# A change to a kernel

A Trainium2 kernel in raw Bass. Each change is traced through the code before it is run; then its result is given, and at the end why.

## The inputs

From the reference program:

~~~python
kernel_name = 'mk_prb_d1_jaxref_r8_327a07'
_drawn_inputs = setup_inputs
def setup_inputs(seed: int=0):
    np.random.seed(seed)
    _w = jnp.asarray
    def _L0_attn_setup():
        import jax, jax.numpy as jnp
        import numpy as np
        D = 128
        K_LOW1 = D // 4
        K_LOW2 = D // 4
        def mix_precision_matmul(x, w):
            d = x.shape[-1]
            w1 = w[:K_LOW1]
            wh = w[K_LOW1:d - K_LOW2]
            w2 = w[d - K_LOW2:]
            y1 = jnp.matmul(x[..., :K_LOW1].astype(jnp.float16), w1.astype(jnp.float16)).astype(jnp.float32)
            yh = jnp.matmul(x[..., K_LOW1:d - K_LOW2], wh)
            y2 = jnp.matmul(x[..., d - K_LOW2:].astype(jnp.float16), w2.astype(jnp.float16)).astype(jnp.float32)
            return y1 + yh + y2
        key = jax.random.key(seed)
        k1, k2, k3, k4 = jax.random.split(key, 4)
        B, N, d = (8, 256, D)
        x = jax.random.normal(k1, (B, N, d), dtype=jnp.float32)
        weight_qkv = jax.random.normal(k2, (d, 3 * d), dtype=jnp.float32) * d ** (-0.5)
        out_w = jax.random.normal(k3, (d, d), dtype=jnp.float32) * d ** (-0.5)
        out_b = jax.random.normal(k4, (d,), dtype=jnp.float32) * 0.01
        return {'x': x, 'weight_qkv': weight_qkv, 'out_w': out_w, 'out_b': out_b}
    _L0_attn_in = _L0_attn_setup()
    def _L0_ffn_setup():
        import jax, jax.numpy as jnp
        import numpy as np
        B, T = (2, 256)
        D_MODEL, D_HIDDEN = (128, 256)
        N_EXPERTS, TOP_K = (8, 2)
        N_TOKENS = B * T
        CAPACITY = 2 * N_TOKENS * TOP_K // N_EXPERTS
        key = jax.random.key(seed)
        k_x, k_rw, k_w, k_v, k_o = jax.random.split(key, 5)
        x = jax.random.normal(k_x, (B, T, D_MODEL), jnp.float32)
        router_w = jax.random.normal(k_rw, (N_EXPERTS, D_MODEL), jnp.float32) * D_MODEL ** (-0.5)
        router_b = jnp.zeros((N_EXPERTS,), jnp.float32)
        W = jax.random.normal(k_w, (N_EXPERTS, D_MODEL, D_HIDDEN), jnp.float32) * D_MODEL ** (-0.5)
        V = jax.random.normal(k_v, (N_EXPERTS, D_MODEL, D_HIDDEN), jnp.float32) * D_MODEL ** (-0.5)
        W_out = jax.random.normal(k_o, (N_EXPERTS, D_HIDDEN, D_MODEL), jnp.float32) * D_HIDDEN ** (-0.5)
        return {'x': x, 'router_w': router_w, 'router_b': router_b, 'W': W, 'V': V, 'W_out': W_out}
    _L0_ffn_in = _L0_ffn_setup()
    _d = {'L0_attn_x': _L0_attn_in['x'], 'L0_attn_weight_qkv': _L0_attn_in['weight_qkv'], 'L0_attn_out_w': _L0_attn_in['out_w'], 'L0_attn_out_b': _L0_attn_in['out_b'], 'L0_ffn_router_w': _L0_ffn_in['router_w'], 'L0_ffn_router_b': _L0_ffn_in['router_b'], 'L0_ffn_W': _L0_ffn_in['W'], 'L0_ffn_V': _L0_ffn_in['V'], 'L0_ffn_W_out': _L0_ffn_in['W_out']}
    _x0 = _d['L0_attn_x']
    _d['L0_attn_x'] = jax.random.normal(jax.random.fold_in(jax.random.key(seed), 1), (4, 1024, 128), dtype=_x0.dtype)
    del _x0
    return _d
def setup_inputs(seed=0):
    import zlib
    import numpy as np
    out = dict(_drawn_inputs(seed))
    spreads = {'L0_ffn_router_b': (0.0, 0.1)}
    factors = {'L0_attn_out_b': 5.679}
    for name, (base, spread) in spreads.items():
        noise = np.random.default_rng([zlib.crc32(name.encode()), seed]).standard_normal(out[name].shape)
        drawn = base * np.exp(spread * noise) if base else spread * noise
        out[name] = jnp.asarray(drawn.astype(out[name].dtype))
    for name, factor in factors.items():
        out[name] = (out[name] * factor).astype(out[name].dtype)
    return out
~~~

## The kernel

This version passes the check below. Parts that the changes do not touch are left out, as marked.

~~~python
from contextlib import ExitStack
import concourse.bass as bass
from concourse import mybir
F32 = mybir.dt.float32
F16 = mybir.dt.float16
I32 = mybir.dt.int32
ALU = mybir.AluOpType
ACT = mybir.ActivationFunctionType
AX = mybir.AxisListType.X
P = 128
EPS = 1e-5
HI, LO = 0, 1
W_SCALE = 64.0
BIG = 3.0e38
STEPS = 4
def block_kernel(nc, x, w_qkv, out_wT, out_b, router_wT, router_b, w_in, v_in, w_out, out):
    B, T, D = x.shape
    N = B * T
    NT = N // P
    BT = T // P
    E, _, H = w_in.shape
    HB = H // P
    CAP = 2 * 512 * 2 // E
    CB = CAP // P
    NS = E * CB
    LOW = D // 4
    G = 4
    NG = NT // G
    ITS = NT // STEPS
    GC = G * P
    RC = 2 * P + 2
    assert D == P and HB == 2 and CB == 2 and BT == 8 and B == 4
    Q_EVAC = 4.0 / (float(D) ** 0.5 * W_SCALE)
    K_EVAC = 1.0 / (4.0 * W_SCALE)
    V_EVAC = 1.0 / W_SCALE
    xg_dram = nc.dram_tensor("xn_hi_lo", (N, 2 * D), F16, kind="Internal").ap()
    sum_dram = nc.dram_tensor("x_bias_experts", (N + CAP, D), F32, kind="Internal").ap()
    with ExitStack() as ctx:
        def sb(name, shape, dt=F32):
            return ctx.enter_context(nc.sbuf_tensor(name, shape, dt))
        def psum(name, shape):
            return ctx.enter_context(nc.psum_tensor(name, shape, F32))
        def sem(name):
            return ctx.enter_context(nc.semaphore(name))
        psS = psum("psS", [P, 2, 2, 512])
        psT = psum("psT", [P, 2, 512])
        psO = psum("psO", [P, 512])
# ... lines 48 to 51 left out
        xT = sb("xT", [P, 2, N], F16)
        qT = sb("qT", [P, 2, N], F16)
        kT = sb("kT", [P, 2, N], F16)
        vp = sb("vp", [P, NT, 2, D], F16)
        attn = sb("attn", [P, NT, D])
        vT = attn[:].rearrange("p n d -> p (n d)").bitcast(F16).rearrange("p (s n) -> p s n", s=2)
        shared = sb("shared", [P, 4096])
        wv_in = shared[:].rearrange("p (e h) -> p e h", e=E)
        half = NS * D
# ... lines 61 to 63 left out
        wo_in = sb("wo_in", [P, E, HB * D])
        wo = sb("wo", [P, 2, E, HB * D], F16)
        pT = sb("pT", [P, 2, 2, T], F16)
        qkv_in = sb("qkv_in", [P, 3 * D])
        w_all = sb("w_all", [P, 3 * D], F16)
        w_mid = sb("w_mid", [P, 2, 3 * D], F16)
        owT_in = sb("owT_in", [P, D])
        owT = sb("owT", [P, 2, D], F16)
        rw_in = sb("rw_in", [P, E])
        rw = sb("rw", [P, 2, E], F16)
# ... lines 74 to 76 left out
        ident16 = sb("ident16", [P, P], F16)
# ... lines 78 to 108 left out
        row_src = sb("row_src", [NT, E, RC], F16)
# ... lines 110 to 124 left out
        def after_xT(k, size, dt=F16):
            return xT_flat[:, k * HB * CAP:k * HB * CAP + size].bitcast(dt) if dt != F16 else \
                xT_flat[:, k * HB * CAP:k * HB * CAP + size]
        HC = HB * CAP
# ... lines 129 to 134 left out
        small_in, w_in_s, wo_in_s = sem("small_in"), sem("w_in"), sem("wo_in")
        zeroed, consts_i, consts = sem("zeroed"), sem("consts_i"), sem("consts")
        stat_s, var_s, std_s, rstd_s, xn_s = sem("stat"), sem("var"), sem("std"), sem("rstd"), sem("xn")
        x_hi, x_lo = sem("x_hi"), sem("x_lo")
        xb_s, xb_out, xg_out = sem("xb"), sem("xb_out"), sem("xg_out")
        small_w = sem("small_w")
        wv_hi, wv_lo, wo_hi, wo_lo, w_up = sem("wv_hi"), sem("wv_lo"), sem("wo_hi"), sem("wo_lo"), sem("w_up")
        xT_ps, xT_s = sem("xT_ps"), sem("xT")
        scores_r = sem("router_scores")
# ... lines 144 to 147 left out
        unit_ps, unit_hi, unit_lo = sem("unit_ps"), sem("unit_hi"), sem("unit_lo")
# ... lines 149 to 160 left out
        XT_CREDIT, UNIT_CREDIT, PV_CREDIT, O_CREDIT, ROW_CREDIT, USED_CREDIT, Y_CREDIT = 2, 4, 1, 1, 1, 4, 1
# ... lines 162 to 167 left out
        def _(sp):
            for b in range(B):
                sp.dma_start(x_sb[:, b * BT:(b + 1) * BT, :], x_t[:, b * BT:(b + 1) * BT, :]).then_inc(x_in[b], 16)
            for b in range(B):
                sp.wait_ge(x_lo, 2 * (b + 1))
                sp.dma_start(xg_t[:, b * BT:(b + 1) * BT, :], xhl[:, b * BT:(b + 1) * BT, :]).then_inc(xg_out, 16)
            for b in range(B):
                sp.wait_ge(xb_s, b + 1)
                sp.dma_start(sum_t[:, b * BT:(b + 1) * BT, :], x_sb[:, b * BT:(b + 1) * BT, :]).then_inc(xb_out, 16)
            sp.dma_start(sum_t[:, NT:NT + CB, :], x_sb[:, 0:CB, :]).then_inc(xb_out, 16)
            sp.wait_ge(added, 16 * NS)
            m = (ITS - 1) * STEPS
            sp.dma_start(x_sb[:, 0:m, :], sum_t[:, 0:m, :]).then_inc(sum_in[0], 16)
            sp.dma_start(x_sb[:, m:NT, :], sum_t[:, m:NT, :]).then_inc(sum_in[1], 16)
            for it in range(ITS - 1):
                t = it * STEPS
                sp.wait_ge(final, it + 1)
                sp.dma_start(out_t[:, t:t + STEPS, :], attn[:, t:t + STEPS, :]).then_inc(out_s, 16)
            for s in range(STEPS):
                t = m + s
                sp.wait_ge(o_done, t + 1 + O_CREDIT)
                sp.dma_start(out_t[:, t, :], attn[:, t, :]).then_inc(out_s, 16)
            sp.wait_ge(out_s, 16 * (ITS - 1 + STEPS))
            sp.wait_ge(xg_out, 16 * B)
        @block.scalar
        def _(act):
# ... lines 194 to 203 left out
            def std_of(b):
                act.wait_ge(var_s, b + 1)
                act.activation(std[:, b * BT:(b + 1) * BT], mv[:, b * BT:(b + 1) * BT, 1], ACT.Sqrt).then_inc(std_s, 1)
            def x_high(b):
                for h in range(2):
                    t = b * BT + h * G
                    act.wait_ge(xn_s, b + 1)
                    act.activation(xhl[:, t:t + G, 0:D], probs[:, b % 2, h * GC:(h + 1) * GC].rearrange(
                        "p (n d) -> p n d", n=G), ACT.Copy).then_inc(x_hi, 1)
            def turned(b):
                for h in range(2):
                    g = 2 * b + h
                    act.wait_ge(xT_ps, g + 1)
                    act.activation(xT[:, :, g * GC:(g + 1) * GC], psT[:, h, :].bitcast(F16).rearrange(
                        "p (s c) -> p s c", s=2), ACT.Copy).then_inc(xT_s, 1)
            std_of(0)
            act.wait_ge(small_in, 80)
            act.activation(w_all[:], qkv_in[:], ACT.Copy, scale=W_SCALE).then_inc(small_w, 1)
            act.activation(owT[:, HI, :], owT_in[:], ACT.Copy, scale=W_SCALE).then_inc(small_w, 1)
            act.activation(rw[:, HI, :], rw_in[:], ACT.Copy, scale=W_SCALE).then_inc(small_w, 1)
            std_of(1)
            x_high(0)
            std_of(2)
            x_high(1)
            turned(0)
            std_of(3)
            x_high(2)
            turned(1)
            x_high(3)
            turned(2)
            turned(3)
            act.preload_act_table(ACT.Exp)
            act.wait_ge(gap_s, 1)
            act.activation(egap[:], gap[:], ACT.Exp).then_inc(egap_s, 1)
            def unit_high(bank, dst, scale):
                act.activation(dst, bank, ACT.Copy, scale=scale).then_inc(unit_hi, 1)
            with act.Fori(0, B) as b:
                for c in range(4):
                    act.wait_ge(unit_ps, 4 * b + c + 1)
                    at = bass.ds((2 * b + c // 2) * GC, GC)
                    dst, scale = (vT[:, HI, at], V_EVAC) if c % 2 == 0 else (kT[:, HI, at], K_EVAC)
                    unit_high(psS[:, c // 2, c % 2, :], dst, scale)
            act.wait_ge(gates_ps, 1)
            act.activation(row_src[:, 0:4, P:2 * P], psO[0:NT, :].rearrange("p (e t) -> p e t", e=4), ACT.Copy).then_inc(row_hi, 1)
            act.activation(row_src[:, 4:8, P:2 * P], psM[0:NT, :].rearrange("p (e t) -> p e t", e=4), ACT.Copy).then_inc(row_hi, 1)
            with act.Fori(0, B) as b:
                for c in range(4):
                    act.wait_ge(unit_ps, 4 * b + c + 1 + 4 * B)
                    g = 2 * b + c // 2
                    if c % 2 == 0:
                        unit_high(psS[:, c // 2, 0, :], qT[:, HI, bass.ds(g * GC, GC)], Q_EVAC)
                    else:
                        unit_high(psS[:, c // 2, 1, :].rearrange("p (n d) -> p n d", n=G), vp[:, bass.ds(g * G, G), HI, :], V_EVAC)
            def exp_of(i, par):
                act.wait_ge(max_done, i + 1)
                act.activation(probs[:, par % 2, :], psS[:, par % 2].rearrange("p a c -> p (a c)"), ACT.Exp,
                               bias=neg_max[:, par % 4:par % 4 + 1],
                               accum_out=row_sum[:, par % 4:par % 4 + 1]).then_inc(exp_done, 1)
            def probs_high(i, par):
                for h in range(2):
                    act.wait_ge(pt_ready, 2 * i + h + 1)
                    if h == 0:
                        act.wait_ge(pv_done, i - 1 + PV_CREDIT)
                    act.activation(pT[:, par % 2, HI, h * 512:(h + 1) * 512], psT[:, h, :], ACT.Copy).then_inc(hi_done, 1)
            def row_out(e, s, j):
                u = 2 * e + j
                act.wait_ge(row_ps, u + 1)
                act.wait_ge(row_used, u + 1 - 4 + USED_CREDIT)
                act.activation(row[:, (2 * s + j) % 4, :], psM[:, 0:RC], ACT.Copy).then_inc(row_sb, 1)
            def tanh_of(e):
                act.wait_ge(b_ps, e + 1)
                act.activation(tanh_b, psM[:], ACT.Tanh, scale=0.5 / W_SCALE).then_inc(tanh_s, 1)
            def hid_high(e, q):
                act.wait_ge(hid_s, e + 1)
                act.activation(hidT[:, q, HI, :], hid[:, q, :], ACT.Copy).then_inc(hid_hi, 1)
            def y_out(e):
                act.wait_ge(y_ps, e + 1)
                for j in range(CB):
                    ins = act.activation(y_sb[:, bass.ds(2 * e + j, 1), :].rearrange("p a d -> p (a d)"),
                                         psM[:, j * D:(j + 1) * D], ACT.Copy,
                                         scale=slot_ws[:, bass.ds(2 * e + j, 1)])
                ins.then_inc(y_s, 1)
            def steps(it, lists=False, experts=False, last=False):
                for s in range(STEPS):
                    i = it * STEPS + s
                    e0 = 2 * (it - 2)
                    if lists:
                        row_out(4 * it + s, s, 0)
                    if experts and s in (1, 2):
                        tanh_of(e0 + s - 1)
                    if not last or s < STEPS - 1:
                        probs_high(i + 1, s + 1)
                    if experts and s == 3:
                        y_out(e0)
                        hid_high(e0 + 1, 1)
                    if not last or s < STEPS - 2:
                        exp_of(i + 2, s + 2)
                    if lists:
                        row_out(4 * it + s, s, 1)
                    if experts and s == 2:
                        hid_high(e0, 0)
                    if experts and s == 3:
                        y_out(e0 + 1)
# ... lines 307 to 320 left out
            steps(7, last=True)
        @block.vector
        def _(dve):
            dve.memset(w_mid[:], 0.0).then_inc(zeroed, 1)
            dve.memset(neg_max[:], 0.0).then_inc(xT_s, XT_CREDIT)
            dve.memset(row_sum[:], 0.0).then_inc(unit_lo, UNIT_CREDIT)
            dve.memset(inv_sum[:], 0.0).then_inc(pv_done, PV_CREDIT)
            dve.memset(count[:], 0.0).then_inc(o_done, O_CREDIT)
            dve.memset(aux[:], 0.0).then_inc(row_sb, ROW_CREDIT)
            dve.memset(slot_w[:], 0.0).then_inc(row_used, USED_CREDIT)
            dve.memset(unused[:], 0.0).then_inc(y_s, Y_CREDIT)
            def stats_of(b):
                dve.wait_ge(x_in[b], 16)
                for t in range(b * BT, (b + 1) * BT):
                    ins = dve.bn_stats(stats[:, t, :], x_sb[:, t, :])
                ins.then_inc(stat_s, 1)
                dve.wait_ge(stat_s, 2 * b + 1)
                for t in range(b * BT, (b + 1) * BT):
                    ins = dve.bn_aggr(mv[:, t, :], stats[:, t, :])
                ins.then_inc(stat_s, 1)
                dve.wait_ge(stat_s, 2 * b + 2)
                v = mv[:, b * BT:(b + 1) * BT, 1]
                dve.tensor_scalar(v, v, EPS, None, ALU.add).then_inc(var_s, 1)
            def normalise(b):
                dve.wait_ge(std_s, b + 1)
                dve.reciprocal(rstd[:, b * BT:(b + 1) * BT], std[:, b * BT:(b + 1) * BT]).then_inc(rstd_s, 1)
                dve.wait_ge(rstd_s, b + 1)
                if b >= 2:
                    dve.wait_ge(x_lo, 2 * (b - 1))
                for k in range(BT):
                    t = b * BT + k
                    ins = dve.tensor_scalar(probs[:, b % 2, k * D:(k + 1) * D], x_sb[:, t, :], mv[:, t, 0:1],
                                            rstd[:, t:t + 1], ALU.subtract, ALU.mult)
                ins.then_inc(xn_s, 1)
            stats_of(0)
            stats_of(1)
            normalise(0)
            stats_of(2)
            normalise(1)
            dve.wait_ge(consts_i, 4)
            dve.tensor_copy(slot_row[:], slot_i[0:NT, :])
            dve.tensor_copy(slot_col[:], slot_col_i[:])
            dve.tensor_scalar(slot_next[:], slot_col_i[:], 1.0, None, ALU.add)
            dve.tensor_scalar(slot_dump[:], slot_col_i[:], float(N - P), None, ALU.add)
            dve.tensor_copy(rank[:], rank_i[:])
            for e in range(E):
                ins = dve.tensor_copy(row_src[:, e, 2 * P:RC], tile_i[:])
            ins.then_inc(consts, 1)
            dve.wait_ge(small_w, 3)
            dve.wait_ge(zeroed, 1)
            for m0 in (LOW, 2 * LOW):
                mid = slice(m0, m0 + LOW)
                dve.tensor_copy(w_mid[mid, HI, :], w_all[mid, :]).then_inc(small_w, 1)
                dve.scalar_tensor_tensor(out=w_mid[mid, LO, :], in0=qkv_in[mid, :], scalar=W_SCALE, in1=w_all[mid, :],
                                         op0=ALU.mult, op1=ALU.subtract).then_inc(small_w, 1)
            dve.scalar_tensor_tensor(out=owT[:, LO, :], in0=owT_in[:], scalar=W_SCALE, in1=owT[:, HI, :],
                                     op0=ALU.mult, op1=ALU.subtract).then_inc(small_w, 1)
            dve.scalar_tensor_tensor(out=rw[:, LO, :], in0=rw_in[:], scalar=W_SCALE, in1=rw[:, HI, :],
                                     op0=ALU.mult, op1=ALU.subtract).then_inc(small_w, 1)
            stats_of(3)
            normalise(2)
            normalise(3)
            n = [0]
            def then(ins):
                n[0] += 1
                ins.then_inc(route, 1)
                dve.wait_ge(route, n[0])
            def over_e(a):
                return a[:].unsqueeze(2).to_broadcast([P, NT, E])
# ... lines 390 to 412 left out
            then(dve.tensor_tensor(first, first, over_e(gate1), ALU.mult))
            then(dve.tensor_tensor(second, second, over_e(gate2), ALU.mult))
            dve.tensor_tensor(ta[:], first, second, ALU.add).then_inc(plan_in, 1)
            def unit_low(bank, hi, lo, scale, done):
                dve.wait_ge(unit_hi, done)
                dve.scalar_tensor_tensor(out=lo, in0=bank, scalar=scale, in1=hi, op0=ALU.mult,
                                         op1=ALU.subtract).then_inc(unit_lo, 1)
            with dve.Fori(0, B) as b:
                for c in range(4):
                    at = bass.ds((2 * b + c // 2) * GC, GC)
                    dst, scale = (vT, V_EVAC) if c % 2 == 0 else (kT, K_EVAC)
                    unit_low(psS[:, c // 2, c % 2, :], dst[:, HI, at], dst[:, LO, at], scale, 4 * b + c + 1)
            dve.wait_ge(counts_ps, 1)
            counts = psT[0:NT].rearrange("p a (e t) -> p (a e) t", e=4)
            dve.tensor_copy(tot[:], counts[:, :, P - 1]).then_inc(tot_s, 1)
            dve.wait_ge(row_hi, 2)
            dve.tensor_tensor(row_lo[:, 0:4, :], psO[0:NT, :].rearrange("p (e t) -> p e t", e=4),
                              row_src[:, 0:4, P:2 * P], ALU.subtract).then_inc(row_lo_s, 1)
            dve.tensor_tensor(row_lo[:, 4:8, :], psM[0:NT, :].rearrange("p (e t) -> p e t", e=4),
                              row_src[:, 4:8, P:2 * P], ALU.subtract).then_inc(row_lo_s, 1)
            dve.wait_ge(start_ps, 1)
            dve.tensor_copy(start[:], psO[0:NT, 0:E])
            dve.wait_ge(tot_s, 1)
            then(dve.tensor_tensor(end[:], psO[0:NT, 0:E], tot[:], ALU.add))
            for e in range(E):
                dve.tensor_scalar(row_src[:, e, 0:P], counts[:, e, :], start[:, e:e + 1], 2.0 * CAP, ALU.add, ALU.min)
                ins = dve.tensor_scalar(before_end[:, e, :], slot_row[:], end[:, e:e + 1], None, ALU.is_lt)
            then(ins)
            for e in range(E):
                ins = dve.scalar_tensor_tensor(out=in_tile[:, e, :], in0=slot_row[:], scalar=start[:, e:e + 1],
                                               in1=before_end[:, e, :], op0=ALU.is_ge, op1=ALU.mult)
            ins.then_inc(plan_s, 1)
            with dve.Fori(0, B) as b:
                for c in range(4):
                    g = 2 * b + c // 2
                    if c % 2 == 0:
                        at = bass.ds(g * GC, GC)
                        unit_low(psS[:, c // 2, 0, :], qT[:, HI, at], qT[:, LO, at], Q_EVAC, 4 * b + c + 1 + 4 * B)
                    else:
                        at = bass.ds(g * G, G)
                        unit_low(psS[:, c // 2, 1, :].rearrange("p (n d) -> p n d", n=G), vp[:, at, HI, :],
                                 vp[:, at, LO, :], V_EVAC, 4 * b + c + 1 + 4 * B)
            def max_of(i, par):
                dve.wait_ge(s_ready, i + 1)
                dve.tensor_reduce(neg_max[:, par % 4:par % 4 + 1], psS[:, par % 2].rearrange("p a c -> p (a c)"),
                                  AX, ALU.max, negate=True).then_inc(max_done, 1)
            def probs_low(i, par):
                for h in range(2):
                    cols = slice(h * 512, (h + 1) * 512)
                    dve.wait_ge(hi_done, 2 * i + h + 1)
                    dve.tensor_tensor(pT[:, par % 2, LO, cols], psT[:, h, :], pT[:, par % 2, HI, cols],
                                      ALU.subtract).then_inc(lo_done, 1)
# ... lines 465 to 487 left out
            def gate_of(e):
                dve.wait_ge(tanh_s, e + 1)
                dve.scalar_tensor_tensor(out=silu, in0=tanh_b, scalar=1.0, in1=psM[:], op0=ALU.add,
                                         op1=ALU.mult).then_inc(silu_s, 1)
            def hidden_of(e, q):
                dve.wait_ge(a_ps, e + 1)
                dve.wait_ge(silu_s, e + 1)
                dve.scalar_tensor_tensor(out=hid[:, q, :], in0=psM[:], scalar=0.5 / (W_SCALE * W_SCALE), in1=silu,
                                         op0=ALU.mult, op1=ALU.mult).then_inc(hid_s, 1)
            def steps(it, lists=False, experts=False, last=False):
                for s in range(STEPS):
                    i = it * STEPS + s
                    e0 = 2 * (it - 2)
                    if experts and s in (2, 3):
                        hidden_of(e0 + s - 2, s - 2)
                    if not last or s < STEPS - 2:
                        max_of(i + 2, s + 2)
                    if experts and s in (1, 2):
                        gate_of(e0 + s - 1)
                    if not last or s < STEPS - 1:
                        probs_low(i + 1, s + 1)
                    if lists:
                        row_read(4 * it + s, s, 0)
                    scale_out(i, s, last)
                    if lists:
                        row_read(4 * it + s, s, 1)
                    if experts and s == 0:
                        dve.wait_ge(tt_ps, it - 2 + 1)
                        dve.tensor_copy(xgT, psM[:].bitcast(F16).rearrange("p (q s c) -> p q s c", q=2, s=2)).then_inc(xgT_s, 1)
# ... lines 517 to 534 left out
        def _(pool):
# ... lines 536 to 540 left out
            pool.memset(ident[:], 0.0).then_inc(zeroed, 1)
            pool.memset(upper[:], 1.0).then_inc(zeroed, 1)
            pool.memset(below[:], 1.0).then_inc(zeroed, 1)
            pool.memset(tile_i[:], 1).then_inc(zeroed, 1)
            pool.wait_ge(zeroed, 6)
            pool.iota(tile_i[:, 0:1], [[0, 1]], base=0, channel_multiplier=P).then_inc(consts_i, 1)
            for t in (ident16, ident):
                pool.affine_select(out=t[:], in_=t[:], compare_op=ALU.not_equal, fill=1.0, base=0, pattern=[[-1, P]],
                                   channel_multiplier=1).then_inc(consts_i, 1)
            pool.affine_select(out=upper[:], in_=upper[:], compare_op=ALU.is_ge, fill=0.0, base=0, pattern=[[1, P]],
                               channel_multiplier=-1).then_inc(consts_i, 1)
            pool.affine_select(out=below[:], in_=below[:], compare_op=ALU.is_gt, fill=0.0, base=0, pattern=[[1, NT]],
                               channel_multiplier=-1).then_inc(consts_i, 1)
            for b in range(B):
                for h in range(2):
                    t = b * BT + h * G
                    pool.wait_ge(x_hi, 2 * b + h + 1)
                    pool.tensor_tensor(xhl[:, t:t + G, D:2 * D], probs[:, b % 2, h * GC:(h + 1) * GC].rearrange(
                        "p (n d) -> p n d", n=G), xhl[:, t:t + G, 0:D], ALU.subtract).then_inc(x_lo, 1)
            pool.wait_ge(small_in, 80)
            bias_b = bias[:].unsqueeze(1).to_broadcast([P, BT, D])
            for b in range(B):
                xb = x_sb[:, b * BT:(b + 1) * BT, :]
# ... lines 564 to 610 left out
        def _(pe):
            def mm(o, a, b, first, last):
                return pe.matmul(o, a, b, start=first, stop=last)
            pe.wait_ge(consts_i, 8)
            pe.wait_ge(small_w, 9)
            with pe.Fori(0, B) as b:
                for h in range(2):
                    g = 2 * b + h
# ... lines 619 to 634 left out
                        mm(o, xT[:, HI, at], rw[:, LO, :], False, False)
                        ins = mm(o, xT[:, LO, at], rw[:, HI, :], False, True)
                    ins.then_inc(scores_r, 1)
            def project(bank, w, at):
                c = slice(w * D, (w + 1) * D)
                mm(bank, w_all[:, c], xT[:, HI, at], True, False)
                mm(bank, w_mid[:, LO, c], xT[:, HI, at], False, False)
                return mm(bank, w_mid[:, HI, c], xT[:, LO, at], False, True)
            with pe.Fori(0, B) as b:
                for c in range(4):
                    pe.wait_ge(unit_lo, 4 * b + c + 1 - 4 + UNIT_CREDIT)
                    at = bass.ds((2 * b + c // 2) * GC, GC)
                    project(psS[:, c // 2, c % 2, :], 2 - c % 2, at).then_inc(unit_ps, 1)
            pe.wait_ge(plan_in, 2)
            for e in range(E):
                ins = mm(psT[0:NT, e // 4, (e % 4) * P:(e % 4 + 1) * P], mask[:, :, e], upper[:], True, True)
# ... lines 651 to 655 left out
            pe.wait_ge(row_lo_s, 2)
            pe.wait_ge(tot_s, 1)
            mm(psO[0:NT, 0:E], below[:], tot[:], True, True).then_inc(start_ps, 1)
            with pe.Fori(0, B) as b:
                for c in range(4):
                    pe.wait_ge(unit_lo, 4 * b + c + 1 - 4 + UNIT_CREDIT + 4 * B)
                    g = 2 * b + c // 2
                    if c % 2 == 0:
                        ins = project(psS[:, c // 2, 0, :], 0, bass.ds(g * GC, GC))
                    else:
                        for t in range(G):
                            o = psS[:, c // 2, 1, t * D:(t + 1) * D]
                            at = bass.ds((g * G + t) * P, P)
                            mm(o, vT[:, HI, at], owT[:, HI, :], True, False)
                            mm(o, vT[:, HI, at], owT[:, LO, :], False, False)
                            ins = mm(o, vT[:, LO, at], owT[:, HI, :], False, True)
                    ins.then_inc(unit_ps, 1)
            def scores(i, batch, par):
                for c in range(2):
                    o = psS[:, par % 2, c, :]
                    at = bass.ds(i * P, P)
                    key = bass.ds(batch * T + c * 512, 512)
                    mm(o, qT[:, HI, at], kT[:, HI, key], True, False)
                    mm(o, qT[:, HI, at], kT[:, LO, key], False, False)
                    ins = mm(o, qT[:, LO, at], kT[:, HI, key], False, True)
                ins.then_inc(s_ready, 1)
# ... lines 682 to 700 left out
            def slot_rows(e, s, j):
                u = 2 * e + j
                pe.wait_ge(row_sb, u + ROW_CREDIT)
                a = in_tile[:, bass.ds(e, 1), j * P:(j + 1) * P].rearrange("p a c -> p (a c)")
                mm(psM[:, 0:RC], a, row_src[:, bass.ds(e, 1), :].rearrange("p a c -> p (a c)"), True, False)
                mm(psM[:, P:2 * P], a, row_lo[:, bass.ds(e, 1), :].rearrange("p a c -> p (a c)"), False,
                   True).then_inc(row_ps, 1)
# ... lines 708 to 727 left out
            def expert_out(e, q):
                pe.wait_ge(hid_lo, e + 1)
                for j in range(CB):
                    o = psM[:, j * D:(j + 1) * D]
                    for c in range(HB):
                        hh, hl = (hidT[:, q, s, c * CAP + j * P:c * CAP + (j + 1) * P] for s in (HI, LO))
                        w_hi, w_lo = (wo[:, s, bass.ds(e, 1), c * D:(c + 1) * D].rearrange("p a d -> p (a d)")
                                      for s in (HI, LO))
                        mm(o, hh, w_hi, c == 0, False)
                        mm(o, hh, w_lo, False, False)
                        ins = mm(o, hl, w_hi, False, c == HB - 1)
                ins.then_inc(y_ps, 1)
            def steps(it, lists=False, experts=False, last=False):
                for s in range(STEPS):
                    i = it * STEPS + s
                    e0 = 2 * (it - 2)
                    if not last or s < STEPS - 2:
                        pe.wait_ge(exp_done, i + 1)
                        scores(i + 2, (it + s // 2) >> 1, s + 2)
                    if lists:
                        slot_rows(4 * it + s, s, 0)
                    if experts and s in (1, 2):
                        pe.wait_ge(xgT_s, it - 2 + 1)
                        if s == 2:
                            pe.wait_ge(hid_s, e0 + 1)
                        branch(e0 + s - 1, s - 1, H).then_inc(b_ps, 1)
                    if experts and s == 3:
                        pe.wait_ge(hid_s, e0 + 2)
                        expert_out(e0, 0)
                    if not last or s < STEPS - 1:
                        turn_probs(i + 1, s + 1, False)
                    weigh_values(i, it >> 1, s)
                    if lists:
                        slot_rows(4 * it + s, s, 1)
                    if experts and s == 0:
                        turn_rows(it - 2)
                    if experts and s in (1, 2):
                        pe.wait_ge(silu_s, e0 + s)
                        branch(e0 + s - 1, s - 1, 0).then_inc(a_ps, 1)
                    if experts and s == 3:
                        pe.wait_ge(y_s, e0 + 1 + Y_CREDIT)
                        expert_out(e0 + 1, 1)
            pe.wait_ge(unit_lo, 8 * B + UNIT_CREDIT)
            scores(0, 0, 0)
            scores(1, 0, 1)
            pe.wait_ge(plan_s, 1)
# ... lines 774 to 783 left out
_INS = ["x", "w_qkv", "out_wT", "out_b", "router_wT", "router_b", "w_in", "v_in", "w_out"]
def kernel(L0_attn_x, L0_attn_weight_qkv, L0_attn_out_w, L0_attn_out_b, L0_ffn_router_w, L0_ffn_router_b,
# ... lines 786 to 794 left out
    for name, a in zip(_INS, given):
        a = _np.ascontiguousarray(a)
        arrays[f"in_{name}"] = a
        args.append(nc.dram_tensor(f"in_{name}", a.shape, _mybir.dt.from_np(a.dtype), kind="ExternalInput").ap())
    args.append(nc.dram_tensor("out", arrays["in_x"].shape, F32, kind="ExternalOutput").ap())
# ... lines 800 to 803 left out
~~~

## The check

Each version is built for the chip and then run in the instruction-level simulator with its race detector on. The run must end, and the outputs must be finite and agree with the reference within bounds. A version can fail by a data race, a semaphore race, a deadlock, NaN or inf, wrong values, a read of memory that it has not written, or a refusal by the build. The simulator fills memory that was never written with NaN and refuses most reads of bytes that still belong to an earlier tile.

## Change 1, to the kernel above

~~~diff
--- before.py
+++ after.py
@@ -31,7 +31,7 @@
     RC = 2 * P + 2
     assert D == P and HB == 2 and CB == 2 and BT == 8 and B == 4
     Q_EVAC = 4.0 / (float(D) ** 0.5 * W_SCALE)
-    K_EVAC = 1.0 / (4.0 * W_SCALE)
+    K_SCALE = 1.0 / 4.0
     V_EVAC = 1.0 / W_SCALE
     xg_dram = nc.dram_tensor("xn_hi_lo", (N, 2 * D), F16, kind="Internal").ap()
     sum_dram = nc.dram_tensor("x_bias_experts", (N + CAP, D), F32, kind="Internal").ap()
@@ -54,7 +54,10 @@
         kT = sb("kT", [P, 2, N], F16)
         vp = sb("vp", [P, NT, 2, D], F16)
         attn = sb("attn", [P, NT, D])
-        vT = attn[:].rearrange("p n d -> p (n d)").bitcast(F16).rearrange("p (s n) -> p s n", s=2)
+        attn_flat = attn[:].rearrange("p n d -> p (n d)")
+        qkv_in = attn_flat[:, 0:3 * D]
+        owT_in = attn_flat[:, 3 * D:4 * D]
+        w_hl, wT = (attn_flat[:, c * D:(c + 3) * D].bitcast(F16).rearrange("p (s c) -> p s c", s=2) for c in (4, 7))
         shared = sb("shared", [P, 4096])
         wv_in = shared[:].rearrange("p (e h) -> p e h", e=E)
         half = NS * D
@@ -64,10 +67,10 @@
         wo_in = sb("wo_in", [P, E, HB * D])
         wo = sb("wo", [P, 2, E, HB * D], F16)
         pT = sb("pT", [P, 2, 2, T], F16)
-        qkv_in = sb("qkv_in", [P, 3 * D])
-        w_all = sb("w_all", [P, 3 * D], F16)
-        w_mid = sb("w_mid", [P, 2, 3 * D], F16)
-        owT_in = sb("owT_in", [P, D])
+        fused = sb("fused", [P, 2, 2 * D], F16)
+        fused_mid = sb("fused_mid", [P, 2 * D], F16)
+        mid = sb("mid", [P, 1])
+        mid_k = sb("mid_k", [P, 1])
         owT = sb("owT", [P, 2, D], F16)
         rw_in = sb("rw_in", [P, E])
         rw = sb("rw", [P, 2, E], F16)
@@ -137,7 +140,9 @@
         stat_s, var_s, std_s, rstd_s, xn_s = sem("stat"), sem("var"), sem("std"), sem("rstd"), sem("xn")
         x_hi, x_lo = sem("x_hi"), sem("x_lo")
         xb_s, xb_out, xg_out = sem("xb"), sem("xb_out"), sem("xg_out")
-        small_w = sem("small_w")
+        mid_s, small_hi, small_lo, band_lo = sem("mid"), sem("small_hi"), sem("small_lo"), sem("band_lo")
+        wT_ps, wT_s, fused_ps, fused_s = sem("wT_ps"), sem("wT"), sem("fused_ps"), sem("fused")
+        k_s = sem("k")
         wv_hi, wv_lo, wo_hi, wo_lo, w_up = sem("wv_hi"), sem("wv_lo"), sem("wo_hi"), sem("wo_lo"), sem("w_up")
         xT_ps, xT_s = sem("xT_ps"), sem("xT")
         scores_r = sem("router_scores")
@@ -216,44 +221,44 @@
                     act.wait_ge(xT_ps, g + 1)
                     act.activation(xT[:, :, g * GC:(g + 1) * GC], psT[:, h, :].bitcast(F16).rearrange(
                         "p (s c) -> p s c", s=2), ACT.Copy).then_inc(xT_s, 1)
+            def unit_high(b):
+                for h in range(2):
+                    g = 2 * b + h
+                    act.wait_ge(unit_ps, 2 * g + 1)
+                    act.activation(qT[:, HI, g * GC:(g + 1) * GC], psS[:, h, 0, :], ACT.Copy, scale=Q_EVAC).then_inc(unit_hi, 1)
+                    act.wait_ge(unit_ps, 2 * g + 2)
+                    act.activation(vp[:, g * G:(g + 1) * G, HI, :], psS[:, h, 1, :].rearrange("p (n d) -> p n d", n=G),
+                                   ACT.Copy, scale=V_EVAC).then_inc(unit_hi, 1)
+            act.wait_ge(small_in, 80)
+            act.activation(w_hl[:, HI, :], qkv_in, ACT.Copy, scale=W_SCALE).then_inc(small_hi, 1)
+            act.activation(owT[:, HI, :], owT_in, ACT.Copy, scale=W_SCALE).then_inc(small_hi, 1)
+            act.activation(rw[:, HI, :], rw_in[:], ACT.Copy, scale=W_SCALE).then_inc(small_hi, 1)
             std_of(0)
-            act.wait_ge(small_in, 80)
-            act.activation(w_all[:], qkv_in[:], ACT.Copy, scale=W_SCALE).then_inc(small_w, 1)
-            act.activation(owT[:, HI, :], owT_in[:], ACT.Copy, scale=W_SCALE).then_inc(small_w, 1)
-            act.activation(rw[:, HI, :], rw_in[:], ACT.Copy, scale=W_SCALE).then_inc(small_w, 1)
             std_of(1)
+            act.wait_ge(wT_ps, 1)
+            act.activation(wT, psS[:, 0, 0, 0:3 * D].bitcast(F16).rearrange("p (s c) -> p s c", s=2), ACT.Copy).then_inc(wT_s, 1)
             x_high(0)
+            act.wait_ge(fused_ps, 1)
+            act.activation(fused[:, HI, :], psO[:, 0:2 * D], ACT.Copy, scale=1.0 / W_SCALE).then_inc(fused_s, 1)
             std_of(2)
+            turned(0)
             x_high(1)
-            turned(0)
+            turned(1)
+            unit_high(0)
             std_of(3)
             x_high(2)
-            turned(1)
+            turned(2)
+            unit_high(1)
             x_high(3)
-            turned(2)
             turned(3)
+            unit_high(2)
+            unit_high(3)
             act.preload_act_table(ACT.Exp)
             act.wait_ge(gap_s, 1)
             act.activation(egap[:], gap[:], ACT.Exp).then_inc(egap_s, 1)
-            def unit_high(bank, dst, scale):
-                act.activation(dst, bank, ACT.Copy, scale=scale).then_inc(unit_hi, 1)
-            with act.Fori(0, B) as b:
-                for c in range(4):
-                    act.wait_ge(unit_ps, 4 * b + c + 1)
-                    at = bass.ds((2 * b + c // 2) * GC, GC)
-                    dst, scale = (vT[:, HI, at], V_EVAC) if c % 2 == 0 else (kT[:, HI, at], K_EVAC)
-                    unit_high(psS[:, c // 2, c % 2, :], dst, scale)
             act.wait_ge(gates_ps, 1)
             act.activation(row_src[:, 0:4, P:2 * P], psO[0:NT, :].rearrange("p (e t) -> p e t", e=4), ACT.Copy).then_inc(row_hi, 1)
             act.activation(row_src[:, 4:8, P:2 * P], psM[0:NT, :].rearrange("p (e t) -> p e t", e=4), ACT.Copy).then_inc(row_hi, 1)
-            with act.Fori(0, B) as b:
-                for c in range(4):
-                    act.wait_ge(unit_ps, 4 * b + c + 1 + 4 * B)
-                    g = 2 * b + c // 2
-                    if c % 2 == 0:
-                        unit_high(psS[:, c // 2, 0, :], qT[:, HI, bass.ds(g * GC, GC)], Q_EVAC)
-                    else:
-                        unit_high(psS[:, c // 2, 1, :].rearrange("p (n d) -> p n d", n=G), vp[:, bass.ds(g * G, G), HI, :], V_EVAC)
             def exp_of(i, par):
                 act.wait_ge(max_done, i + 1)
                 act.activation(probs[:, par % 2, :], psS[:, par % 2].rearrange("p a c -> p (a c)"), ACT.Exp,
@@ -321,7 +326,8 @@
             steps(7, last=True)
         @block.vector
         def _(dve):
-            dve.memset(w_mid[:], 0.0).then_inc(zeroed, 1)
+            dve.memset(mid[:], 0.0).then_inc(mid_s, 1)
+            dve.memset(mid_k[:], 0.0).then_inc(mid_s, 1)
             dve.memset(neg_max[:], 0.0).then_inc(xT_s, XT_CREDIT)
             dve.memset(row_sum[:], 0.0).then_inc(unit_lo, UNIT_CREDIT)
             dve.memset(inv_sum[:], 0.0).then_inc(pv_done, PV_CREDIT)
@@ -329,6 +335,10 @@
             dve.memset(aux[:], 0.0).then_inc(row_sb, ROW_CREDIT)
             dve.memset(slot_w[:], 0.0).then_inc(row_used, USED_CREDIT)
             dve.memset(unused[:], 0.0).then_inc(y_s, Y_CREDIT)
+            dve.wait_ge(mid_s, 2)
+            for m0 in (LOW, 2 * LOW):
+                dve.memset(mid[m0:m0 + LOW], 1.0).then_inc(mid_s, 1)
+                dve.memset(mid_k[m0:m0 + LOW], K_SCALE).then_inc(mid_s, 1)
             def stats_of(b):
                 dve.wait_ge(x_in[b], 16)
                 for t in range(b * BT, (b + 1) * BT):
@@ -352,11 +362,39 @@
                     ins = dve.tensor_scalar(probs[:, b % 2, k * D:(k + 1) * D], x_sb[:, t, :], mv[:, t, 0:1],
                                             rstd[:, t:t + 1], ALU.subtract, ALU.mult)
                 ins.then_inc(xn_s, 1)
+            def unit_low(b):
+                for h in range(2):
+                    g = 2 * b + h
+                    at = slice(g * GC, (g + 1) * GC)
+                    dve.wait_ge(unit_hi, 2 * g + 1)
+                    dve.scalar_tensor_tensor(out=qT[:, LO, at], in0=psS[:, h, 0, :], scalar=Q_EVAC, in1=qT[:, HI, at],
+                                             op0=ALU.mult, op1=ALU.subtract).then_inc(unit_lo, 1)
+                    at = slice(g * G, (g + 1) * G)
+                    dve.wait_ge(unit_hi, 2 * g + 2)
+                    dve.scalar_tensor_tensor(out=vp[:, at, LO, :], in0=psS[:, h, 1, :].rearrange("p (n d) -> p n d", n=G),
+                                             scalar=V_EVAC, in1=vp[:, at, HI, :], op0=ALU.mult,
+                                             op1=ALU.subtract).then_inc(unit_lo, 1)
             stats_of(0)
+            dve.wait_ge(small_hi, 3)
+            for w_in_f32, hi, lo in ((qkv_in, w_hl[:, HI, :], w_hl[:, LO, :]), (owT_in, owT[:, HI, :], owT[:, LO, :]),
+                                     (rw_in[:], rw[:, HI, :], rw[:, LO, :])):
+                dve.scalar_tensor_tensor(out=lo, in0=w_in_f32, scalar=W_SCALE, in1=hi, op0=ALU.mult,
+                                         op1=ALU.subtract).then_inc(small_lo, 1)
+            dve.wait_ge(mid_s, 6)
+            dve.wait_ge(small_lo, 3)
+            dve.tensor_scalar(w_hl[:, LO, :], w_hl[:, LO, :], mid[:, 0:1], None, ALU.mult).then_inc(band_lo, 1)
             stats_of(1)
             normalise(0)
+            dve.wait_ge(fused_s, 1)
+            dve.scalar_tensor_tensor(out=fused[:, LO, :], in0=psO[:, 0:2 * D], scalar=1.0 / W_SCALE, in1=fused[:, HI, :],
+                                     op0=ALU.mult, op1=ALU.subtract).then_inc(fused_s, 1)
+            dve.tensor_scalar(fused_mid[:], fused[:, HI, :], mid[:, 0:1], None, ALU.mult).then_inc(fused_s, 1)
             stats_of(2)
             normalise(1)
+            unit_low(0)
+            stats_of(3)
+            normalise(2)
+            unit_low(1)
             dve.wait_ge(consts_i, 4)
             dve.tensor_copy(slot_row[:], slot_i[0:NT, :])
             dve.tensor_copy(slot_col[:], slot_col_i[:])
@@ -366,20 +404,9 @@
             for e in range(E):
                 ins = dve.tensor_copy(row_src[:, e, 2 * P:RC], tile_i[:])
             ins.then_inc(consts, 1)
-            dve.wait_ge(small_w, 3)
-            dve.wait_ge(zeroed, 1)
-            for m0 in (LOW, 2 * LOW):
-                mid = slice(m0, m0 + LOW)
-                dve.tensor_copy(w_mid[mid, HI, :], w_all[mid, :]).then_inc(small_w, 1)
-                dve.scalar_tensor_tensor(out=w_mid[mid, LO, :], in0=qkv_in[mid, :], scalar=W_SCALE, in1=w_all[mid, :],
-                                         op0=ALU.mult, op1=ALU.subtract).then_inc(small_w, 1)
-            dve.scalar_tensor_tensor(out=owT[:, LO, :], in0=owT_in[:], scalar=W_SCALE, in1=owT[:, HI, :],
-                                     op0=ALU.mult, op1=ALU.subtract).then_inc(small_w, 1)
-            dve.scalar_tensor_tensor(out=rw[:, LO, :], in0=rw_in[:], scalar=W_SCALE, in1=rw[:, HI, :],
-                                     op0=ALU.mult, op1=ALU.subtract).then_inc(small_w, 1)
-            stats_of(3)
-            normalise(2)
             normalise(3)
+            unit_low(2)
+            unit_low(3)
             n = [0]
             def then(ins):
                 n[0] += 1
@@ -413,15 +440,6 @@
             then(dve.tensor_tensor(first, first, over_e(gate1), ALU.mult))
             then(dve.tensor_tensor(second, second, over_e(gate2), ALU.mult))
             dve.tensor_tensor(ta[:], first, second, ALU.add).then_inc(plan_in, 1)
-            def unit_low(bank, hi, lo, scale, done):
-                dve.wait_ge(unit_hi, done)
-                dve.scalar_tensor_tensor(out=lo, in0=bank, scalar=scale, in1=hi, op0=ALU.mult,
-                                         op1=ALU.subtract).then_inc(unit_lo, 1)
-            with dve.Fori(0, B) as b:
-                for c in range(4):
-                    at = bass.ds((2 * b + c // 2) * GC, GC)
-                    dst, scale = (vT, V_EVAC) if c % 2 == 0 else (kT, K_EVAC)
-                    unit_low(psS[:, c // 2, c % 2, :], dst[:, HI, at], dst[:, LO, at], scale, 4 * b + c + 1)
             dve.wait_ge(counts_ps, 1)
             counts = psT[0:NT].rearrange("p a (e t) -> p (a e) t", e=4)
             dve.tensor_copy(tot[:], counts[:, :, P - 1]).then_inc(tot_s, 1)
@@ -431,27 +449,17 @@
             dve.tensor_tensor(row_lo[:, 4:8, :], psM[0:NT, :].rearrange("p (e t) -> p e t", e=4),
                               row_src[:, 4:8, P:2 * P], ALU.subtract).then_inc(row_lo_s, 1)
             dve.wait_ge(start_ps, 1)
-            dve.tensor_copy(start[:], psO[0:NT, 0:E])
+            then(dve.tensor_copy(start[:], psO[0:NT, 0:E]))
             dve.wait_ge(tot_s, 1)
             then(dve.tensor_tensor(end[:], psO[0:NT, 0:E], tot[:], ALU.add))
+            dve.tensor_tensor(row_src[:, :, 0:P], counts, start[:].unsqueeze(2).to_broadcast([NT, E, P]), ALU.add)
             for e in range(E):
-                dve.tensor_scalar(row_src[:, e, 0:P], counts[:, e, :], start[:, e:e + 1], 2.0 * CAP, ALU.add, ALU.min)
                 ins = dve.tensor_scalar(before_end[:, e, :], slot_row[:], end[:, e:e + 1], None, ALU.is_lt)
             then(ins)
             for e in range(E):
                 ins = dve.scalar_tensor_tensor(out=in_tile[:, e, :], in0=slot_row[:], scalar=start[:, e:e + 1],
                                                in1=before_end[:, e, :], op0=ALU.is_ge, op1=ALU.mult)
             ins.then_inc(plan_s, 1)
-            with dve.Fori(0, B) as b:
-                for c in range(4):
-                    g = 2 * b + c // 2
-                    if c % 2 == 0:
-                        at = bass.ds(g * GC, GC)
-                        unit_low(psS[:, c // 2, 0, :], qT[:, HI, at], qT[:, LO, at], Q_EVAC, 4 * b + c + 1 + 4 * B)
-                    else:
-                        at = bass.ds(g * G, G)
-                        unit_low(psS[:, c // 2, 1, :].rearrange("p (n d) -> p n d", n=G), vp[:, at, HI, :],
-                                 vp[:, at, LO, :], V_EVAC, 4 * b + c + 1 + 4 * B)
             def max_of(i, par):
                 dve.wait_ge(s_ready, i + 1)
                 dve.tensor_reduce(neg_max[:, par % 4:par % 4 + 1], psS[:, par % 2].rearrange("p a c -> p (a c)"),
@@ -542,7 +550,7 @@
             pool.memset(upper[:], 1.0).then_inc(zeroed, 1)
             pool.memset(below[:], 1.0).then_inc(zeroed, 1)
             pool.memset(tile_i[:], 1).then_inc(zeroed, 1)
-            pool.wait_ge(zeroed, 6)
+            pool.wait_ge(zeroed, 5)
             pool.iota(tile_i[:, 0:1], [[0, 1]], base=0, channel_multiplier=P).then_inc(consts_i, 1)
             for t in (ident16, ident):
                 pool.affine_select(out=t[:], in_=t[:], compare_op=ALU.not_equal, fill=1.0, base=0, pattern=[[-1, P]],
@@ -551,12 +559,22 @@
                                channel_multiplier=-1).then_inc(consts_i, 1)
             pool.affine_select(out=below[:], in_=below[:], compare_op=ALU.is_gt, fill=0.0, base=0, pattern=[[1, NT]],
                                channel_multiplier=-1).then_inc(consts_i, 1)
+            def keys(b):
+                at = slice(b * T, (b + 1) * T)
+                pool.wait_ge(xT_s, 2 * (b + 1) + XT_CREDIT)
+                pool.tensor_scalar(kT[:, HI, at], xT[:, HI, at], K_SCALE, 0.0, ALU.mult, ALU.add).then_inc(k_s, 1)
+                pool.tensor_scalar(kT[:, LO, at], xT[:, LO, at], mid_k[:, 0:1], 0.0, ALU.mult, ALU.add).then_inc(k_s, 1)
+            pool.wait_ge(mid_s, 6)
             for b in range(B):
+                if b >= 2:
+                    keys(b - 2)
                 for h in range(2):
                     t = b * BT + h * G
                     pool.wait_ge(x_hi, 2 * b + h + 1)
                     pool.tensor_tensor(xhl[:, t:t + G, D:2 * D], probs[:, b % 2, h * GC:(h + 1) * GC].rearrange(
                         "p (n d) -> p n d", n=G), xhl[:, t:t + G, 0:D], ALU.subtract).then_inc(x_lo, 1)
+            keys(2)
+            keys(3)
             pool.wait_ge(small_in, 80)
             bias_b = bias[:].unsqueeze(1).to_broadcast([P, BT, D])
             for b in range(B):
@@ -612,7 +630,22 @@
             def mm(o, a, b, first, last):
                 return pe.matmul(o, a, b, start=first, stop=last)
             pe.wait_ge(consts_i, 8)
-            pe.wait_ge(small_w, 9)
+            pe.wait_ge(small_lo, 3)
+            pe.wait_ge(band_lo, 1)
+            bank = psS[:, 0, 0, 0:3 * D].bitcast(F16)
+            for s in (HI, LO):
+                for w in range(3):
+                    ins = pe.transpose(bank[:, (3 * s + w) * D:(3 * s + w + 1) * D], w_hl[:, s, w * D:(w + 1) * D], ident16[:])
+            ins.then_inc(wT_ps, 1)
+            pe.wait_ge(wT_s, 1)
+            for c in range(2):
+                o = psO[:, c * D:(c + 1) * D]
+                (l_hi, r_hi), (l_lo, r_lo) = ((wT[:, s, 0:D], wT[:, s, D:2 * D]) if c == 0 else
+                                              (wT[:, s, 2 * D:3 * D], owT[:, s, :]) for s in (HI, LO))
+                mm(o, l_hi, r_hi, True, False)
+                mm(o, l_hi, r_lo, False, False)
+                ins = mm(o, l_lo, r_hi, False, True)
+            ins.then_inc(fused_ps, 1)
             with pe.Fori(0, B) as b:
                 for h in range(2):
                     g = 2 * b + h
@@ -635,16 +668,23 @@
                         mm(o, xT[:, HI, at], rw[:, LO, :], False, False)
                         ins = mm(o, xT[:, LO, at], rw[:, HI, :], False, True)
                     ins.then_inc(scores_r, 1)
-            def project(bank, w, at):
-                c = slice(w * D, (w + 1) * D)
-                mm(bank, w_all[:, c], xT[:, HI, at], True, False)
-                mm(bank, w_mid[:, LO, c], xT[:, HI, at], False, False)
-                return mm(bank, w_mid[:, HI, c], xT[:, LO, at], False, True)
-            with pe.Fori(0, B) as b:
-                for c in range(4):
-                    pe.wait_ge(unit_lo, 4 * b + c + 1 - 4 + UNIT_CREDIT)
-                    at = bass.ds((2 * b + c // 2) * GC, GC)
-                    project(psS[:, c // 2, c % 2, :], 2 - c % 2, at).then_inc(unit_ps, 1)
+                for h in range(2):
+                    g = 2 * b + h
+                    pe.wait_ge(fused_s, 3)
+                    pe.wait_ge(unit_lo, 2 * g + 1 - 4 + UNIT_CREDIT)
+                    o = psS[:, h, 0, :]
+                    at = bass.ds(g * GC, GC)
+                    mm(o, fused[:, HI, 0:D], xT[:, HI, at], True, False)
+                    mm(o, fused[:, LO, 0:D], xT[:, HI, at], False, False)
+                    mm(o, fused_mid[:, 0:D], xT[:, LO, at], False, True).then_inc(unit_ps, 1)
+                    pe.wait_ge(unit_lo, 2 * g + 2 - 4 + UNIT_CREDIT)
+                    for t in range(G):
+                        o = psS[:, h, 1, t * D:(t + 1) * D]
+                        at = bass.ds((g * G + t) * P, P)
+                        mm(o, xT[:, HI, at], fused[:, HI, D:2 * D], True, False)
+                        mm(o, xT[:, HI, at], fused[:, LO, D:2 * D], False, False)
+                        ins = mm(o, xT[:, LO, at], fused_mid[:, D:2 * D], False, True)
+                    ins.then_inc(unit_ps, 1)
             pe.wait_ge(plan_in, 2)
             for e in range(E):
                 ins = mm(psT[0:NT, e // 4, (e % 4) * P:(e % 4 + 1) * P], mask[:, :, e], upper[:], True, True)
@@ -656,20 +696,6 @@
             pe.wait_ge(row_lo_s, 2)
             pe.wait_ge(tot_s, 1)
             mm(psO[0:NT, 0:E], below[:], tot[:], True, True).then_inc(start_ps, 1)
-            with pe.Fori(0, B) as b:
-                for c in range(4):
-                    pe.wait_ge(unit_lo, 4 * b + c + 1 - 4 + UNIT_CREDIT + 4 * B)
-                    g = 2 * b + c // 2
-                    if c % 2 == 0:
-                        ins = project(psS[:, c // 2, 0, :], 0, bass.ds(g * GC, GC))
-                    else:
-                        for t in range(G):
-                            o = psS[:, c // 2, 1, t * D:(t + 1) * D]
-                            at = bass.ds((g * G + t) * P, P)
-                            mm(o, vT[:, HI, at], owT[:, HI, :], True, False)
-                            mm(o, vT[:, HI, at], owT[:, LO, :], False, False)
-                            ins = mm(o, vT[:, LO, at], owT[:, HI, :], False, True)
-                    ins.then_inc(unit_ps, 1)
             def scores(i, batch, par):
                 for c in range(2):
                     o = psS[:, par % 2, c, :]
@@ -767,7 +793,8 @@
                     if experts and s == 3:
                         pe.wait_ge(y_s, e0 + 1 + Y_CREDIT)
                         expert_out(e0 + 1, 1)
-            pe.wait_ge(unit_lo, 8 * B + UNIT_CREDIT)
+            pe.wait_ge(unit_lo, 4 * B + UNIT_CREDIT)
+            pe.wait_ge(k_s, 2 * B)
             scores(0, 0, 0)
             scores(1, 0, 1)
             pe.wait_ge(plan_s, 1)
~~~

### Trace

1. Hunks in order.
- Constants: `K_EVAC` becomes `K_SCALE = 1.0 / 4.0`.
- Buffers: `vT` goes. `qkv_in`, `owT_in`, `w_hl` and `wT` become views of `attn`. `w_all` and `w_mid` go; `fused`, `fused_mid`, `mid`, `mid_k` come.
- Semaphores: `small_w` is replaced by `mid_s`, `small_hi`, `small_lo`, `band_lo`, `wT_ps`, `wT_s`, `fused_ps`, `fused_s`, `k_s`.
- ACT: weight casts come first, then the `wT` and `fused` evacuations; `unit_high` is interleaved with `turned`.
- DVE: mask memsets, weight low halves, `fused` low and mid, `unit_low` per batch; the row start loses its `ALU.min`.
- Pool: `zeroed` count 5, and `keys` writes `kT`.
- PE: six transposes into `psS[:,0,0]`, two products into `psO`, units inside the `Fori`; final waits are `unit_lo` at 4*B+credit and `k_s` at 2*B.

2. Do the views of `attn` overlap? `attn` has 4096 fp32 columns. `qkv_in` is 0:384, `owT_in` 384:512, `w_hl` 512:896, `wT` 896:1280. A 384-column view is 768 fp16, which is [2, 384]. They are disjoint. The next printed use of `attn` is the output phase, after PE has consumed `wT`, so the chain through `fused_ps`, `fused_s` and the units separates them. The `scale_out` body and the loads of `small_in` are left out. SBUF shrinks: 4352 bytes leave, about 1.5 KiB arrive.

3. Is the algebra right? The transposes give `wT[:, s]` = Wq^T, Wk^T, Wv^T, each scaled by 64. For c=0, `lhsT.T @ rhs` is Wq·Wk^T times 4096. Evacuation by 1/64 leaves 64M. The unit gives 64·M^T·x, and `Q_EVAC` makes it 4/sqrt(128) times M^T·x. `kT` is x/4, so the score is qk/sqrt(128). For c=1, Wv times `owT` times 64, then `V_EVAC`, gives the projected value. Both agree with the old forms.

4. Is the mixed precision kept? The old `w_mid` was zero outside partitions 32:96, so weight low and x low counted only there. Now `w_hl[:, LO]` is multiplied by `mid`, `fused_mid` is HI times `mid`, and kT LO uses `mid_k`, which is 0.25 in that band. The full `fused[:, LO]` is a rounding remainder of the product and is needed in all rows. Ranges: 64W is about 6, 64M similar, both safe in fp16. Dropped lo·lo terms are near 2^-22.

5. Masks: `mid` and `mid_k` are zeroed (`mid_s` 2), waited on, then four memsets at partitions 32 and 64 give 6. DVE waits 6 before multiplying; Pool waits 6 before `keys`. The in-place mask of `w_hl[:, LO]` follows `dve.wait_ge(small_lo, 3)`, and PE waits `band_lo`. Written before read, closed.

6. `zeroed`: the DVE memset of `w_mid` contributed one of the old 6; with it removed, 5 remain for Pool. Four are printed and one lies in left-out lines; the old total of 6 implies it.

7. PSUM at the start. The transposes write 768 fp16, 1536 bytes, in one bank, with fp16 input and output. ACT reads them after `wT_ps`; PE waits `wT_s`, so the first unit into `psS[:,0,0]` follows the read. In `psO`, group c=1's `start` clears bits only after group c=0 is finished; the Trainium skill's PSUM page says the clear touches bits and not data, so columns 0:128 survive. ACT reads `psO` first, and DVE waits `fused_s` 1, which only ACT can supply by then.

8. Could router scores overwrite `psO` early? Their bank, and whether they wait on `xT_s`, is in left-out lines. If they follow `turned(0)`, as consumers of `xT` must, that comes after `std_of(2)`, which waits `var_s` 3, issued by DVE after its `psO` read. So even that choice of bank would be ordered.

9. Unit credits: `UNIT_CREDIT` is 4. PE waits 2g+1 and 2g+2. For g=0 and 1 these are 1..4, met by the credit. g=2 waits 5, the first `unit_low`, which frees bank (h=0, 0). Last, g=7 waits 15 and 16: g=5's pair is done. The final wait is 20 = 16+4. ACT's read of each bank precedes DVE's by `unit_hi`; the next ACT read is in another bank.

10. Does the new interleaving hang? ACT casts need only `small_in`; DVE stats0, low halves and stats1 follow; PE transposes; ACT `wT`, then `x_high(0)` on normalise(0); fused evacuations; stats2; `std_of(2)`. `turned(0)` needs Pool's x_lo 2, available. `x_high(1)` needs normalise(1), available. `turned(1)` needs PE b=1 transposes, past b=0 units on credit. `unit_high(0)` lets `unit_low(0)`, stats3, `std_of(3)`, normalise(2) run; the latter waits x_lo 2.
Pool `keys(0)` waits `xT_s` 4, given by `turned(0)`, before x_lo 5. PE b=1 units need unit_lo 5..8, given by `unit_low(0)`. `turned(2)`, `unit_high(1)`, `unit_low(1)` (unit_lo 12), normalise(3) on x_lo 4, `x_high(3)`, `keys(1)` on `xT_s` 6, `turned(3)` follow. `keys(2)`, `keys(3)` wait 8 and 10 = 2+8. No cycle is found.

11. `kT` and the reuse of `xT`: `scores` waits `k_s` 8, all `keys` writes. The `after_xT` views reuse `xT`; those printed for the expert phase (`xgT`, `hidT`, `hid`, `tanh_b`, `silu`) are written in steps after `scores`, hence after the `keys` reads. Earlier users, if any, are not printed. Pool's `tensor_scalar` takes only SBUF operands.

12. Row start without the min: `counts + start` may reach 4096, finite in fp16 but inexact above 2048. `in_tile` selects only a tile with start <= slot < end and slot < 256, so a selected value is below 384 and exact; others are multiplied by zero. `start` is now waited on by `then`. The read spans both `psT` banks with one PSUM operand, legal; `plan_s` comes from a later DVE instruction, and the engine is strict FIFO.

13. Semaphore sources: `fused_s` 3 needs every increment; `small_lo`, `band_lo`, `k_s` each have one engine. `unit_lo` comes from DVE alone. `xT_s` has DVE's credit and ACT's turns, but ACT's turns depend on later DVE work, so the credit is always first. No ambiguous meeting is visible.

14. Weighing: no fault was reached. The riskiest new access is DVE's read of `psO` for `fused[:, LO]`, closed by `pe.wait_ge(fused_s, 3)` for the units and by the `var_s` chain for `turned(0)`. Remaining doubt is in left-out users of `attn` and `xT`. The forecast is a pass.

Verdict before the run: it passes the check (chance of passing: 84 in 100).

### Result

The version passed the check.

## Why change 1 passed

A near version deadlocked:

~~~text
DeadlockException: Deadlock detected!
simulate(): machine quiescent with 41 timeline(s) still parked — deadlock:
  core 0 I-1304: parked on SemWait { wait: SyncWait { sync_type: semaphore, id: 115, ant_name: Some("x_hi"), wait_mode: sem_ge_imm, wait_value: Some(5), wait_reg: None }, receive_overhead_ns: 35 }
  core 0 I-138: parked on SemWait { wait: SyncWait { sync_type: semaphore, id: 111, ant_name: Some("var"), wait_mode: sem_ge_imm, wait_value: Some(4), wait_reg: None }, receive_overhead_ns: 8 }
[cut]
~~~

From that version to this one:

~~~diff
--- before.py
+++ after.py
@@ -244,7 +244,7 @@
             turned(0)
             x_high(1)
-            std_of(3)
             turned(1)
             unit_high(0)
+            std_of(3)
             x_high(2)
             turned(2)
~~~

The easiest place to break is the order of two in-order instruction streams. DVE runs `unit_low(0)` before `stats_of(3)`, and `unit_low(0)` waits for `unit_hi` 1 to 4, which only `unit_high(0)` on ACT raises. `std_of(3)` waits for `var_s` 4, which only `stats_of(3)` raises. So ACT must issue `unit_high(0)` before `std_of(3)`, and here it does.

The near version put `std_of(3)` ahead of `turned(1)` and `unit_high(0)`. ACT then parks on `var` 4, DVE can go no further than `unit_low(0)`, and the cycle closes. The message shows ACT's wait as `var` with `wait_value: Some(4)`. It also shows `x_hi` with `Some(5)`, which is Pool's wait at b=2, h=0 for `x_high(2)`, queued on ACT behind the parked wait. DVE's parked wait is likely among the cut lines.

The rule comes from the code: each engine meets its waits in program order, and an increment queued behind a wait cannot help meet it. The Trainium skill's queue text agrees, calling the ScalarE and VectorE queues strict FIFO. The cycle needs no special timing, so it should hang a chip too (not run).

The trace in hindsight. Step 10 decided it: "`unit_high(0)` lets `unit_low(0)`, stats3, `std_of(3)`" run is the very order that the near version reversed. Its numbers recount: `unit_lo` 5 to 8 after `unit_low(0)`, 12 after `unit_low(1)`, `xT_s` 4, 6, 8 and 10 for `keys`. Step 14 named the `psO` read as riskiest, while the near run points to ACT's order. 

Step 8 and the `xT_ps` part of step 10 rested on left-out PE lines, step 6 on an unseen fifth memset, and step 11 on unprinted definitions of `xgT`, `hidT`, `hid`, `tanh_b` and `silu`. The pass settles these doubts for the simulator only; it does not settle them for the chip.

To carry over. When evacuation work is interleaved with statistics on two in-order engines, list both engines' waits in program order and check that each increment stands ahead of any wait that depends on it, as `unit_high(0)` must precede `std_of(3)` here.
